# Second layer norm statistics moved to accumulator outputs, the Scalar engine and GpSimd; router bias moved into the matmul; routing stages rescheduled

A Trainium2 kernel in raw Bass, reviewed for correctness before it was run.

## The reference

~~~python
import numpy as np
import jax
import jax.numpy as jnp
def _softmax(x, axis=-1):
    return jax.nn.softmax(x, axis=axis)
def _gelu(x):
    return jax.nn.gelu(x, approximate=True)
def _silu(x):
    return jax.nn.silu(x)
def _sigmoid(x):
    return jax.nn.sigmoid(x)
def _layernorm(x, axis=-1, eps=1e-05):
    m = jnp.mean(x, axis=axis, keepdims=True)
    v = jnp.var(x, axis=axis, keepdims=True)
    return (x - m) / jnp.sqrt(v + eps)
def _scatter_add(tgt, idx, src, axis=0):
    return tgt.at[idx].add(src)
def _segment_sum(src, seg, n):
    return jax.ops.segment_sum(src, seg, n)
kernel_name = 'mk_adj_ffn_d1_adj_r2_d3022d'
def setup_inputs(seed: int=0):
    np.random.seed(seed)
    _w = jnp.asarray
    def _rec_inputs():
        import jax
        import jax.numpy as jnp
        _gk = jax.random.key(seed)
        x = -0.0005207 + 1.001 * jax.random.normal(jax.random.fold_in(_gk, 1), (2048, 128), jnp.float32)
        _w = (1.0 + jnp.arange(2048, dtype=jnp.float32)) ** (-0.5)
        _w = _w / _w.mean()
        _pij = jnp.clip(0.00195312 * _w[:, None] * _w[None, :], 0.0, 1.0)
        _a = jax.random.uniform(jax.random.fold_in(_gk, 2), (2048, 2048)) < _pij
        adj = _a.astype(jnp.int32)
        return (x, adj)
    x, adj = _rec_inputs()
    def _L0_gnn_setup():
        import jax, jax.numpy as jnp
        import numpy as np
        N = 4096
        D_IN = 128
        D_OUT = 128
        NEG_INF = -9000000000000000.0
        key = jax.random.key(seed)
        k1, k2, k3, k4 = jax.random.split(key, 4)
        node_features = jax.random.normal(k1, (N, D_IN), dtype=jnp.float32)
        adjacency_matrix = jax.random.randint(k2, (N, N), 0, 2, dtype=jnp.int32)
        W = jax.random.normal(k3, (D_OUT, D_IN), dtype=jnp.float32) / np.sqrt(D_IN)
        b_W = jnp.zeros((D_OUT,), dtype=jnp.float32)
        a_vec = jax.random.normal(k4, (2 * D_OUT,), dtype=jnp.float32) / np.sqrt(2 * D_OUT)
        b_a = jnp.zeros((1,), dtype=jnp.float32)
        return {'node_features': node_features, 'adjacency_matrix': adjacency_matrix, 'W': W, 'b_W': b_W, 'a_vec': a_vec, 'b_a': b_a}
    _L0_gnn_all = _L0_gnn_setup()
    _L0_gnn_in = {k: v for k, v in _L0_gnn_all.items() if k in ('W', 'b_W', 'a_vec', 'b_a')}
    del _L0_gnn_all
    def _L0_ffn_setup():
        import jax, jax.numpy as jnp
        import numpy as np
        D_IN, D_HID, D_OUT = (128, 256, 128)
        N_EXPERTS, TOP_K = (64, 2)
        B, S = (8, 2048)
        key = jax.random.key(seed)
        ks = jax.random.split(key, 8)
        scale_in = 1.0 / np.sqrt(D_IN)
        scale_hid = 1.0 / np.sqrt(D_HID)
        return {'x': jax.random.normal(ks[0], (B, S, D_IN), dtype=jnp.float32), 'Wr': jax.random.uniform(ks[1], (D_IN, N_EXPERTS), jnp.float32, -scale_in, scale_in), 'br': jax.random.uniform(ks[2], (N_EXPERTS,), jnp.float32, -scale_in, scale_in), 'W1': jax.random.uniform(ks[3], (N_EXPERTS, D_IN, D_HID), jnp.float32, -scale_in, scale_in), 'b1': jax.random.uniform(ks[4], (N_EXPERTS, D_HID), jnp.float32, -scale_in, scale_in), 'W2': jax.random.uniform(ks[5], (N_EXPERTS, D_HID, D_OUT), jnp.float32, -scale_hid, scale_hid), 'b2': jax.random.uniform(ks[6], (N_EXPERTS, D_OUT), jnp.float32, -scale_hid, scale_hid)}
    _L0_ffn_all = _L0_ffn_setup()
    _L0_ffn_in = {k: v for k, v in _L0_ffn_all.items() if k in ('Wr', 'br', 'W1', 'b1', 'W2', 'b2')}
    del _L0_ffn_all
    return {'x': x, 'adj': adj, 'L0_gnn_W': _L0_gnn_in['W'], 'L0_gnn_b_W': _L0_gnn_in['b_W'], 'L0_gnn_a_vec': _L0_gnn_in['a_vec'], 'L0_gnn_b_a': _L0_gnn_in['b_a'], 'L0_ffn_Wr': _L0_ffn_in['Wr'], 'L0_ffn_br': _L0_ffn_in['br'], 'L0_ffn_W1': _L0_ffn_in['W1'], 'L0_ffn_b1': _L0_ffn_in['b1'], 'L0_ffn_W2': _L0_ffn_in['W2'], 'L0_ffn_b2': _L0_ffn_in['b2']}
def reference(x, adj, L0_gnn_W, L0_gnn_b_W, L0_gnn_a_vec, L0_gnn_b_a, L0_ffn_Wr, L0_ffn_br, L0_ffn_W1, L0_ffn_b1, L0_ffn_W2, L0_ffn_b2):
    import jax
    import jax.numpy as jnp
    def _L0_gnn_ref(node_features, adjacency_matrix, W, b_W, a_vec, b_a):
        import jax, jax.numpy as jnp
        import numpy as np
        N = 4096
        D_IN = 128
        D_OUT = 128
        NEG_INF = -9000000000000000.0
        h = node_features @ W.T + b_W
        a1, a2 = (a_vec[:D_OUT], a_vec[D_OUT:])
        e = (h @ a1)[:, None] + (h @ a2)[None, :] + b_a[0]
        e = jnp.where(e > 0, e, 0.2 * e)
        scores = jnp.where(adjacency_matrix > 0, e, jnp.float32(NEG_INF))
        attention = jax.nn.softmax(scores, axis=1)
        h_prime = attention @ h
        return h_prime
    def _L0_ffn_ref(x, Wr, br, W1, b1, W2, b2):
        import jax, jax.numpy as jnp
        import numpy as np
        D_IN, D_HID, D_OUT = (128, 256, 128)
        N_EXPERTS, TOP_K = (64, 2)
        B, S = (8, 2048)
        Bx, Sx, D = x.shape
        xf = x.reshape(-1, D)
        T = xf.shape[0]
        E = Wr.shape[1]
        logits = xf @ Wr + br
        topk_logits, topk_idx = jax.lax.top_k(logits, TOP_K)
        gates = jax.nn.softmax(topk_logits, axis=1)
        combine = jnp.zeros((T, E), xf.dtype).at[jnp.arange(T)[:, None], topk_idx].add(gates)
        out = jnp.zeros((T, W2.shape[-1]), xf.dtype)
        for e in range(E):
            h = jax.nn.relu(xf @ W1[e] + b1[e])
            y = h @ W2[e] + b2[e]
            out = out + combine[:, e:e + 1] * y
        return out.reshape(Bx, Sx, -1)
    x = x + _L0_gnn_ref(_layernorm(x, axis=-1), adj, L0_gnn_W, L0_gnn_b_W, L0_gnn_a_vec, L0_gnn_b_a)
    x = x + _L0_ffn_ref(_layernorm(x, axis=-1)[None], L0_ffn_Wr, L0_ffn_br, L0_ffn_W1, L0_ffn_b1, L0_ffn_W2, L0_ffn_b2)[0]
    return x
_drawn_inputs = setup_inputs
def setup_inputs(seed=0):
    import zlib
    import numpy as np
    out = dict(_drawn_inputs(seed))
    spreads = {'L0_gnn_b_W': (0.0, 0.1)}
    factors = {'L0_ffn_b1': 4.594}
    for name, (base, spread) in spreads.items():
        noise = np.random.default_rng([zlib.crc32(name.encode()), seed]).standard_normal(out[name].shape)
        drawn = base * np.exp(spread * noise) if base else spread * noise
        out[name] = jnp.asarray(drawn.astype(out[name].dtype))
    for name, factor in factors.items():
        out[name] = (out[name] * factor).astype(out[name].dtype)
    return out
~~~

## The kernel before

This version passed the check below.

Parts that the change does not touch are left out, as marked.

~~~python
from contextlib import ExitStack
import concourse.bass as bass
from concourse import mybir
def build(nc, x, adj, weights, biases, w1, b1, w2, b2, out):
    F32, BF16, I32, U32 = mybir.dt.float32, mybir.dt.bfloat16, mybir.dt.int32, mybir.dt.uint32
    ALU, ACT = mybir.AluOpType, mybir.ActivationFunctionType
    AX = mybir.AxisListType
    P = 128
    N, D = x.shape
    T = N // P
    E = b2.shape[0]
    HID = w2.shape[2] * P
    HB = HID // P
    TOPK = 2
    GRP = 4
    START = [0, 4, 8, 10, 12, 14, 15, T]
    NG = len(START) - 1
    SIZE = [START[q + 1] - START[q] for q in range(NG)]
    SLOT = [0, GRP, 0, 2, GRP, GRP + 2, GRP + 3]
    COUNTED = 2
    LAST = [START[q + 1] - 1 for q in range(NG)]
    PLACED = [(0, 0, 8), (0, 1, 9), (0, 2, 10), (0, 3, 11), (1, 4, 12), (1, 5, 13), (1, 6, 13), (1, 7, 14), (2, 8, 15)]
    LNS = [(t, t + 2) for t in range(0, T - 2, 2)] + [(T - 2, T - 1), (T - 1, T)]
    CB = 4
    ROW = D + 2
    ID_COL, GATE_COL = D, D + 1
    NB = TOPK * N // P + 1
    NG2 = (NB + 1) // 2
    STRIDE = N + 2
    DUMP = TOPK * N
    PAIRS = NB + E - 1
    UH, UY, UG = 4, 2, 8
    UW, RING, LATE = 4, 48, 4
    PACK = 4
    WORDS = -(-PAIRS // PACK)
    TAB = PACK * WORDS
    assert TOPK * E == P and TAB <= P and NB <= 64 and E <= 64
    EPS = 1e-5
    SLOPE = 0.2
    PENALTY = 2.0 ** 53
    HIGHEST = 3.0e38
    MAGIC = 1.5 * 2.0 ** 23
    ROUND = (P - 1) / (2.0 * P)
    AHEAD = 3
    ctx = ExitStack()
    with ctx:
        def sb(name, shape, dt=F32):
            return ctx.enter_context(nc.sbuf_tensor(name, shape, dt))
        def sem(name):
            return ctx.enter_context(nc.semaphore(name))
        table = nc.dram_tensor("table", (E * STRIDE + TOPK * P, ROW), I32, kind="Internal").ap()
        result = nc.dram_tensor("result", (DUMP + E + TOPK * P, D), F32, kind="Internal").ap()
        HEAD = 8
        arena = sb("arena", [P, HEAD * HID + 12 * N + 2 * T])
        def carver(at):
            def carve(width, *dims):
                view = arena[:, at[0]:at[0] + width]
# ... lines 58 to 130 left out
        expo = sb("expo", [P, T])
        wts = sb("wts", [P, 2 * D + E + 4])
        w_s, wt_s, wr_s = wts[:, 0:D], wts[:, D:2 * D + 1], wts[:, 2 * D + 1:2 * D + 1 + E]
        a_s, bw_c = wts[:, 2 * D + 1 + E:2 * D + 3 + E], wts[:, 2 * D + 3 + E:2 * D + 4 + E]
        a_sum = sb("a_sum", [P, 1])
        bss = sb("bss", [P, D + 1 + E])
        hbias, br_s = bss[:, 0:D + 1], bss[:, D + 1:D + 1 + E]
        b2_s = sb("b2_s", [TOPK * E, D])
        st = sb("st", [P, T, 6])
        mv = sb("mv", [P, T, 2])
        ve = sb("ve", [P, T])
        rstd = sb("rstd", [P, T])
        st2, mv2, ve2, rstd2 = st, mv, ve, rstd
        tneg = sb("tneg", [P, T])
        r8 = sb("r8", [P, T])
        c_lo = sb("c_lo", [P, T])
        rinv = sb("rinv", [P, T])
        lg = sb("lg", [P, GRP, E])
        top8 = sb("top8", [P, GRP, 8])
        idx8 = sb("idx8", [P, GRP, 8], U32)
        idxf = sb("idxf", [P, T, TOPK])
        hot = sb("hot", [P, TOPK, 2 * GRP, E])
        both = sb("both", [P, 2 * GRP, E], BF16)
        cnt = sb("cnt", [P, COUNTED + 1, E], BF16)
        cnt_t = sb("cnt_t", [P, 2, E], BF16)
        rk = sb("rk", [P, TOPK, GRP, E])
        rank = sb("rank", [P, TOPK, GRP])
        pos = sb("pos", [P, T, TOPK], I32)
        gd = sb("gd", [P, GRP])
        ge = sb("ge", [P, GRP])
        gs = sb("gs", [P, GRP])
        gate = sb("gate", [P, TOPK, T])
        nm2 = sb("nm2", [P, T])
        bank = [ctx.enter_context(nc.psum_tensor(f"bank{i}", [P, 512], F32)) for i in range(8)]
        OB, M0, M1 = bank[4:6], bank[6], bank[7]
        LB, RB = [M0] * (NG - 1) + [bank[1]], [M1] * (NG - 1) + [bank[2]]
# ... lines 167 to 202 left out
        s_pen = sem("s_pen")
        s_z = sem("s_z")
        s_s8 = sem("s_s8")
        s_rv = sem("s_rv")
        s_lo = sem("s_lo")
        s_low = sem("s_low")
        s_lk = sem("s_lk")
        s_pt = sem("s_pt")
        s_ea = sem("s_ea")
        s_o = sem("s_o")
        s_ri = sem("s_ri")
        s_x1 = sem("s_x1")
        s_st2 = sem("s_st2")
        s_mv2 = sem("s_mv2")
        s_ve2 = sem("s_ve2")
        s_rstd2 = sem("s_rstd2")
        s_row = sem("s_row")
        s_x2t = sem("s_x2t")
        s_x2s = sem("s_x2s")
        s_lgp = sem("s_lgp")
        s_lg = sem("s_lg")
        s_dve = sem("s_dve")
        s_gd = sem("s_gd")
        s_ge = sem("s_ge")
        s_gate = sem("s_gate")
        s_both = sem("s_both")
# ... lines 229 to 291 left out
        def _(sp):
            xt = x.rearrange("(p t) d -> p t d", p=P)
            for c in range(4):
                sp.dma_start(xs[:, 4 * c:4 * c + 4, :], xt[:, 4 * c:4 * c + 4, :]).then_inc(d_x[c], 16)
            for k in range(TOPK):
                sp.dma_start(b2_s[k * E:(k + 1) * E, :], b2).then_inc(d_bias, 16)
# ... lines 298 to 323 left out
            for c in range(4):
                sp.wait_ge(s_f2, c + 1)
                sp.dma_start(ot[:, 4 * c:4 * c + 4, :], xs[:, 4 * c:4 * c + 4, :]).then_inc(d_out, 16)
            sp.wait_ge(d_out, 64)
        @block.gpsimd
        def _(pool):
            def link(ins, n=[0]):
                n[0] += 1
                ins.then_inc(s_pl, 1)
# ... lines 333 to 348 left out
            pool.iota(ids[:, :, :], pattern=[[1, T], [N, TOPK]], base=0, channel_multiplier=T)
            link(pool.iota(pidx_i[:, :], pattern=[[1, 1]], base=0, channel_multiplier=1))
            pool.tensor_copy(iota_p[:, :], iota_i[:, :])
            pool.tensor_copy(pidx[:, :], pidx_i[:, :])
# ... lines 353 to 355 left out
            for c in range(4):
                pool.wait_ge(s_stat, c + 1)
                ct = slice(4 * c, 4 * c + 4)
                pool.tensor_tensor(rstd[:, ct], ve[:, ct], expo[:, ct], ALU.pow).then_inc(s_rstd, 1)
                pool.wait_ge(s_rstd, c + 1)
                pool.tensor_tensor(nm2[:, ct], nm2[:, ct], rstd[:, ct], ALU.mult).then_inc(s_nm, 1)
                if c == 0:
                    load(1)
            load(2)
            load(3)
            def rstd_of(i):
                t0, t1 = LNS[i]
                pool.wait_ge(s_ve2, i + 1)
                pool.tensor_tensor(rstd2[:, t0:t1], ve2[:, t0:t1], expo[:, t0:t1], ALU.pow).then_inc(s_rstd2, 1)
                pool.wait_ge(s_rstd2, i + 1)
                pool.tensor_tensor(nm2[:, t0:t1], nm2[:, t0:t1], rstd2[:, t0:t1], ALU.mult).then_inc(s_nm2, 1)
            def counts(q):
                pool.wait_ge(s_both, q + 1)
                b = both[:, kept(q), :]
                acc = cnt[:, q, :]
                for g in range(SIZE[q] - 1):
                    link(pool.tensor_tensor(cnt_t[:, g % 2, :], acc, b[:, g, :], ALU.add))
                    acc = cnt_t[:, g % 2, :]
                pool.tensor_tensor(cnt[:, q + 1, :], acc, b[:, SIZE[q] - 1, :], ALU.add).then_inc(s_cnt, 1)
            def place(q, t):
                pool.wait_ge(s_pos, q + 1)
                for k in range(TOPK):
                    pool.indirect_dma_start(table[:, :], bass.IndirectOffsetOnAxis(pos[:, t, k:k + 1], 0),
                                            rows_out[:, t, k, :].bitcast(I32), None).then_inc(d_put, 16)
            load(4)
            pool.tensor_copy(before_f[0:E, :], before[0:E, 0:E])
            pool.tensor_copy(upto_f[0:E, :], upto[0:E, 0:E])
            pool.tensor_scalar(upto_h[0:E, :], upto[0:E, 0:E], 0.5, None, ALU.mult)
            pool.tensor_scalar(part[:, :], iota_p[0:E, :], -1.0 / P, ROUND, ALU.mult, ALU.add)
            pool.tensor_scalar(first_row[:, :], pidx[0:E, :], float(STRIDE), -0.5, ALU.mult, ALU.add)
            pool.memset(turn_e[:, :], -1.0)
            pool.iota(steps_i[:, 0:TAB], pattern=[[1, TAB]], base=int(MAGIC), channel_multiplier=-1)
            pool.iota(steps_i[:, TAB:TAB + NB], pattern=[[1, NB]], base=int(MAGIC), channel_multiplier=0)
            link(pool.iota(steps_i[:, TAB + NB:TAB + NB + NG2], pattern=[[P, NG2]], base=0, channel_multiplier=1))
            pool.affine_select(out=turn_e[:, :], in_=turn_e[:, :], compare_op=ALU.not_equal, fill=RING - 1.0,
                               base=1 - RING, pattern=[[1, 1]], channel_multiplier=1)
            pool.tensor_copy(steps[:, :], steps_i[:, :]).then_inc(s_tri, 1)
            pool.wait_ge(s_tri, 1)
            for s in range(T):
                if s + 5 < T:
                    load(s + 5)
                if s >= 4 and s % 2 == 0:
                    rstd_of(s // 2 - 2)
                for q in range(COUNTED):
                    if s == LAST[q] + 4:
                        counts(q)
                for q, t, at in PLACED:
                    if s == at:
                        place(q, t)
            rstd_of(6)
            place(2, 9)
            rstd_of(7)
            for t in (10, 11):
                place(3, t)
            rstd_of(8)
            for q in range(4, NG):
                for t in range(START[q], START[q + 1]):
                    place(q, t)
            pool.wait_ge(s_rows, 1)
            pool.wait_ge(s_pad, 1)
            pool.indirect_dma_start(table[:, :], bass.IndirectOffsetOnAxis(pad_at[:, 0:1], 0),
                                    padrow[0:E, 0, :].bitcast(I32), None).then_inc(d_put, 16)
            pool.wait_ge(s_gidx, 1)
            pool.wait_ge(d_tail, 16)
# ... lines 425 to 434 left out
            for b in range(NB):
# ... lines 436 to 439 left out
                else:
                    pairs_through = pool.value_load(rtab[:, b:b + 1], min_val=1, max_val=PAIRS)
                    pool.wait_ge(e_acc, pairs_through)
                    pool.nop(nofuse=True)
                    pool.tensor_scalar(y_all[:, b, :], y_all[:, b, :], slot_gate[:, b:b + 1], None, ALU.mult).then_inc(e_gated, 1)
                    pool.wait_ge(e_gated, b + 1)
                pool.indirect_dma_start(result[:, :], bass.IndirectOffsetOnAxis(slot_id[:, b:b + 1], 0),
                                        y_all[:, b, :], None).then_inc(e_put, 16)
        @block.scalar
        def _(act):
            act.dma_start(wts[:, :], weights).then_inc(d_wts, 16)
            act.dma_start(bss[:, :], biases.to_broadcast([P, D + 1 + E])).then_inc(d_bss, 16)
            act.wait_ge(d_wts, 16)
            act.activation(a2rep[:, :], a_s[:, 1:2].to_broadcast([P, P]), ACT.Copy)
            act.activation(bwrep[:, :], bw_c[:, 0:1].to_broadcast([P, P]), ACT.Copy)
            act.activation(a_sum[:, :], a_s[:, 0:1], ACT.Identity, bias=a_s[:, 1:2]).then_inc(s_prep, 1)
            def scale(c):
                act.wait_ge(s_nm, c + 1)
                for t in range(4 * c, 4 * c + 4):
                    ins = act.activation(xh[:, t, :], xs[:, t, :], ACT.Identity, bias=nm2[:, t:t + 1], scale=rstd[:, t:t + 1])
                ins.then_inc(s_norm, 1)
            def trow_evac(b):
                act.wait_ge(s_tr, b + 1)
                act.activation(trow[:, 512 * b:512 * b + 512], bank[b][:, :], ACT.Copy, scale=-1.0).then_inc(s_trs, 1)
            scale(0)
            act.wait_ge(s_wa, 1)
            act.wait_ge(d_bss, 16)
            act.activation(a2w[:, :], bank[4][:, 0:P], ACT.Copy)
            act.activation(wt_s[:, D:D + 1], bank[5][:, 0:1], ACT.Copy)
            act.activation(hbias[:, D:D + 1], bank[6][:, 0:1], ACT.Identity, bias=hbias[:, D:D + 1]).then_inc(s_was, 1)
            act.wait_ge(s_was, 1)
            act.activation(lift[:, :], hbias[:, D:D + 1], ACT.Copy, scale=1.0 - SLOPE).then_inc(s_lift, 1)
            scale(1)
            scale(2)
# ... lines 474 to 479 left out
            def h_evac(c):
                act.wait_ge(s_h, c + 1)
                act.activation(h[:, 2 * c:2 * c + 2, 0:D + 1],
                               bank[4 + c % 4][:, 0:2 * (D + 1)].rearrange("p (t d) -> p t d", t=2), ACT.Copy).then_inc(s_hs, 1)
            def slope(t0, t1):
                act.wait_ge(s_hs, t1 // 2)
                act.activation(s8[:, t0:t1], h[:, t0:t1, D], ACT.Identity, bias=lift[:, 0:1], scale=1.0 - SLOPE).then_inc(s_s8, 1)
            h_evac(0)
            h_evac(1)
# ... lines 489 to 492 left out
            def scores(t):
# ... lines 494 to 496 left out
                    slope(4, T)
                if t in (0, 4):
                    act.wait_ge(s_s8, 1 + t // 4)
                act.wait_ge(s_z, t + 1)
                act.activation(r8[:, t:t + 1], tneg[:, t:t + 1], ACT.Relu, bias=s8[:, t:t + 1], scale=SLOPE - 1.0).then_inc(s_rv, 1)
                act.wait_ge(s_rv, t + 1)
                act.activation(c_lo[:, t:t + 1], tneg[:, t:t + 1], ACT.Identity, bias=r8[:, t:t + 1], scale=-SLOPE).then_inc(s_lo, 1)
                act.wait_ge(s_lo, t + 1)
                act.activation(low(t), z_r[:, t % 3, :], ACT.Identity, bias=c_lo[:, t:t + 1], scale=SLOPE).then_inc(s_low, 1)
            def evac(t):
                for b in range(4):
                    for q in range(NG):
                        if b == 2 and t == LAST[q] + 2:
                            route_a(q)
                    act.wait_ge(s_pt, 4 * t + b + 1)
                    if t >= 2:
                        act.wait_ge(s_o, t - 1)
                    act.activation(pt_r[:, t % 2, CB * b:CB * b + CB, :].rearrange("p c i -> p (c i)"),
                                   bank[b][:, :], ACT.Exp, scale=-1.0).then_inc(s_ea, 1)
            def norm(t):
                act.wait_ge(s_nm2, t // 2 + 1 if t < T - 1 else T // 2 + 1)
                act.activation(rows_out[:, t, :, 0:D],
                               xs[:, t, :].rearrange("p (k d) -> p k d", k=1).to_broadcast([P, TOPK, D]),
                               ACT.Identity, bias=nm2[:, t:t + 1], scale=rstd2[:, t:t + 1]).then_inc(s_row, 1)
            def route_a(q):
                act.wait_ge(s_x2t, q + 1)
                n = SIZE[q] * P
                act.activation(x2T[:, 0:n], LB[q][:, 0:n], ACT.Copy).then_inc(s_x2s, 1)
            def route_b(q):
                n = SIZE[q]
                act.wait_ge(s_gd, q + 1)
                act.activation(ge[:, 0:n], gd[:, 0:n], ACT.Exp).then_inc(s_ge, 1)
            for s in range(T):
                scores(s)
                if s == 1:
                    act.wait_ge(s_rows, 1)
                    act.dma_start(table[E * STRIDE:E * STRIDE + TOPK * P, :].rearrange("(p j) w -> p (j w)", j=TOPK),
                                  padrow[:, 1:1 + TOPK, :].rearrange("p j w -> p (j w)").bitcast(I32)).then_inc(d_tail, 16)
                if s >= 4 and s % 2 == 0:
                    norm(s - 4)
                    norm(s - 3)
                if s >= 1:
                    evac(s - 1)
                for q in range(NG):
                    if s == LAST[q] + 4:
                        route_b(q)
            norm(T - 4)
            norm(T - 3)
            evac(T - 1)
            norm(T - 2)
            route_a(5)
            route_b(4)
            norm(T - 1)
            route_b(5)
            route_a(6)
            route_b(6)
            for b0, b1_ in ((0, 16), (16, NB)):
                act.activation(y_all[:, b0:b1_, :],
                               ident[:, :].rearrange("p (b d) -> p b d", b=1).to_broadcast([P, b1_ - b0, D]), ACT.Copy, scale=0.0).then_inc(s_zero, 1)
            act.wait_ge(s_tp, 6)
            act.activation(b1p[:, :, :], b1_at.rearrange("p (b i) -> p b i", b=HB), ACT.Copy).then_inc(s_b1, 1)
            def x_evac(g):
                act.wait_ge(e_xt, g + 1)
                act.activation(xT_all[:, 2 * P * g:2 * P * g + 2 * P].rearrange("p (h j i) -> p h j i", h=2, j=2),
                               xp(g).rearrange("p (j h i) -> p h j i", h=2, j=2), ACT.Copy).then_inc(e_xts, 1)
            def relu(p):
                act.wait_ge(e_h, p + 1)
                act.activation(hT[:, p % UH, 0, :], hp(p, 0), ACT.Relu, bias=b1p[:, 0, p:p + 1]).then_inc(e_ha, 1)
            def fetch(p):
                if RING <= p < E and (p - RING) % LATE == 0:
                    act.wait_ge(d_late1[(p - RING) // LATE], 16)
                if p >= UW:
# ... lines 569 to 589 left out
        def _(dve):
            chain = [0]
            def link(ins):
                chain[0] += 1
                ins.then_inc(s_dve, 1)
                dve.wait_ge(s_dve, chain[0])
            def stats(c):
# ... lines 597 to 603 left out
                dve.tensor_scalar(nm2[:, 4 * c:4 * c + 4], mv[:, 4 * c:4 * c + 4, 0], -1.0, None, ALU.mult)
                dve.tensor_scalar(ve[:, 4 * c:4 * c + 4], mv[:, 4 * c:4 * c + 4, 1], EPS, None, ALU.add).then_inc(s_stat, 1)
            def xT_evac(b):
                dve.wait_ge(s_xT, b + 1)
# ... lines 608 to 632 left out
            def penalty(t):
                dve.wait_ge(d_adj[t % 4], 16 * (t // 4 + 1))
                if t >= 2:
                    dve.wait_ge(s_z, t - 1)
                dve.tensor_scalar(pen[:, t % 2, :], adj_r[:, t % 4, :], 0, PENALTY, ALU.is_le, ALU.mult).then_inc(s_pen, 1)
            def scores(t):
                if t == 0:
# ... lines 640 to 642 left out
                dve.wait_ge(s_pen, t + 1)
                dve.tensor_tensor_reduce(out=z_r[:, t % 3, :], in0=pen[:, t % 2, :], in1=trow[:, :], scale=1.0,
                                         scalar=HIGHEST, op0=ALU.add, op1=ALU.min, accum_out=tneg[:, t:t + 1]).then_inc(s_z, 1)
            def leaky(t):
                dve.wait_ge(s_low, t + 1)
                z = z_r[:, t % 3, :]
                dve.scalar_tensor_tensor(z, z, tneg[:, t:t + 1], low(t), ALU.subtract, ALU.min).then_inc(s_lk, 1)
            def residual(t):
                dve.wait_ge(s_o, t + 1)
                dve.reciprocal(rinv[:, t:t + 1], OB[t % 2][:, D + 1:D + 2]).then_inc(s_ri, 1)
                dve.wait_ge(s_ri, t + 1)
                if t == 0:
                    dve.wait_ge(s_lifted, 1)
                dve.scalar_tensor_tensor(xs[:, t, :], OB[t % 2][:, 0:D], rinv[:, t:t + 1], xs[:, t, :],
                                         ALU.mult, ALU.add).then_inc(s_x1, 1)
                dve.wait_ge(s_x1, t + 1)
                dve.bn_stats(st2[:, t, :], xs[:, t, :]).then_inc(s_st2, 1)
                dve.wait_ge(s_st2, t + 1)
                dve.bn_aggr(mv2[:, t, :], st2[:, t, :]).then_inc(s_mv2, 1)
                for i, (t0, t1) in enumerate(LNS):
                    if t == t1 - 1:
                        dve.wait_ge(s_mv2, t1)
                        dve.tensor_scalar(nm2[:, t0:t1], mv2[:, t0:t1, 0], -1.0, None, ALU.mult)
                        dve.tensor_scalar(ve2[:, t0:t1], mv2[:, t0:t1, 1], EPS, None, ALU.add).then_inc(s_ve2, 1)
            def top2(q):
                n = SIZE[q]
                dve.wait_ge(s_lgp, q + 1)
                dve.tensor_tensor(lg[:, 0:n, :], LB[q][:, 0:n * E].rearrange("p (g e) -> p g e", g=n),
                                  br_s[:, :].rearrange("p (g e) -> p g e", g=1).to_broadcast([P, n, E]), ALU.add).then_inc(s_lg, 1)
                dve.wait_ge(s_lg, q + 1)
                for g in range(n):
                    ins = dve.max(top8[:, g, :], lg[:, g, :])
                link(ins)
                dve.tensor_tensor(gd[:, 0:n], top8[:, 0:n, 1], top8[:, 0:n, 0], ALU.subtract).then_inc(s_gd, 1)
                for g in range(n):
                    ins = dve.max_index(idx8[:, g, :], top8[:, g, :], lg[:, g, :])
                link(ins)
                rows = slice(START[q], START[q + 1])
                link(dve.tensor_copy(idxf[:, rows, :], idx8[:, 0:n, 0:TOPK]))
                if q >= COUNTED:
                    dve.wait_ge(s_cnt, min(q // 2, COUNTED))
                link(dve.tensor_tensor(hot[:, :, kept(q), :],
                                       iota_e[:, :].rearrange("p (k g e) -> p k g e", k=1, g=1).to_broadcast([P, TOPK, n, E]),
                                       idxf[:, rows, :].rearrange("p g (k e) -> p k g e", e=1).to_broadcast([P, TOPK, n, E]), ALU.is_equal))
                dve.tensor_tensor(both[:, kept(q), :], hot[:, 0, kept(q), :], hot[:, 1, kept(q), :], ALU.add).then_inc(s_both, 1)
            def place(q):
                n = SIZE[q]
                rows = slice(START[q], START[q + 1])
                dve.wait_ge(s_ge, q + 1)
                link(dve.tensor_scalar(gs[:, 0:n], ge[:, 0:n], 1.0, None, ALU.add))
                link(dve.reciprocal(gate[:, 0, rows], gs[:, 0:n]))
                dve.tensor_tensor(gate[:, 1, rows], ge[:, 0:n], gate[:, 0, rows], ALU.mult).then_inc(s_gate, 1)
                dve.wait_ge(s_rk, q + 1)
                link(dve.tensor_tensor(rk[:, :, 0:n, :],
                                       RB[q][:, 0:n * E].rearrange("p (k g e) -> p k g e", k=1, g=n).to_broadcast([P, TOPK, n, E]),
                                       hot[:, :, kept(q), :], ALU.mult))
# ... lines 699 to 701 left out
                dve.scalar_tensor_tensor(pos[:, rows, :].rearrange("p g k -> p k g"), idxf[:, rows, :].rearrange("p g k -> p k g"), float(STRIDE),
                                         rank[:, :, 0:n], ALU.mult, ALU.add).then_inc(s_pos, 1)
            def base(q):
                dve.wait_ge(s_b2, q + 1)
                xq = xs[:, 4 * q:4 * q + 4, :].rearrange("p g d -> p (g d)")
                dve.tensor_tensor(xq, xq, bank[q][:, :], ALU.add).then_inc(s_base, 1)
            xT_evac(0)
            penalty(0)
# ... lines 710 to 718 left out
            for c in range(4):
                xc = xs[:, 4 * c:4 * c + 4, :]
                ins = dve.tensor_tensor(xc, xc, hbias[:, 0:D].rearrange("p (t d) -> p t d", t=1).to_broadcast([P, 4, D]), ALU.add)
            ins.then_inc(s_lifted, 1)
            scores(0)
            for s in range(1, T):
                scores(s)
                if s + 1 < T:
                    penalty(s + 1)
                if s >= 3:
                    residual(s - 3)
                leaky(s - 1)
                if s == T - 1:
                    residual(T - 3)
                for q in range(NG):
                    if s == LAST[q] + 4:
                        top2(q)
                    if s == LAST[q] + 5:
                        place(q)
            leaky(T - 1)
            place(3)
            residual(T - 2)
            top2(4)
            residual(T - 1)
            place(4)
            top2(5)
            place(5)
            top2(6)
            place(6)
            c_e, side_e, w_e = (num[:, k:k + 1] for k in range(3))
# ... lines 749 to 751 left out
            dve.wait_ge(s_tp, 1)
            dve.tensor_scalar(halves[:, :], M0[0:E, 0:1], 0.5, MAGIC, ALU.mult, ALU.add).then_inc(s_half, 1)
            dve.tensor_scalar(pad_at[:, :], M0[0:E, 0:1], first_row[:, :], None, ALU.add).then_inc(s_pad, 1)
            dve.wait_ge(s_half, 1)
            dve.tensor_scalar(edge[0:E, :], halves[:, :], MAGIC, 2.0 / P, ALU.subtract, ALU.mult).then_inc(s_edge, 1)
            dve.tensor_scalar(c_e, halves[:, :], 2.0, -2.0 * MAGIC, ALU.mult, ALU.add)
            dve.tensor_scalar(side_e, halves[:, :], 2.0, P - 2.0 * MAGIC, ALU.mult, ALU.add)
            dve.tensor_scalar(w_e, halves[:, :], -1.0, MAGIC + STRIDE // 2, ALU.mult, ALU.add).then_inc(s_num, 1)
            dve.wait_ge(s_tp, 2)
            dve.tensor_scalar(mark[:, :], ends, MAGIC, None, ALU.add).then_inc(s_mark, 1)
            dve.wait_ge(s_mark, 1)
            dve.wait_ge(s_num, 1)
# ... lines 764 to 767 left out
            dve.wait_ge(s_frac, 1)
            dve.tensor_scalar(in_block, part[:, :], frac[:, :], None, ALU.is_le).then_inc(s_where, 1)
            dve.tensor_scalar(r_blk[0:E, :], pair_of, last_e, None, ALU.is_gt)
            dve.tensor_scalar(r_slot[:, :], pair_of, last_e, turn_e[:, :], ALU.is_gt, ALU.mult).then_inc(s_step, 1)
            dve.wait_ge(s_step, 1)
            dve.tensor_scalar(r_lo[0:E, :], pair_of, last_e, side_e, ALU.is_gt, ALU.mult)
            dve.tensor_scalar(r_hi[0:E, :], pair_of, first_e, c_e, ALU.is_ge, ALU.mult)
            dve.scalar_tensor_tensor(r_hot[:, :], pair_of, first_e, r_blk[0:E, :], ALU.is_ge, ALU.subtract).then_inc(s_step, 1)
            dve.wait_ge(s_tp, 3)
            dve.tensor_tensor(gidx, M1[:, 0:NG2], slot_at, ALU.add).then_inc(s_gidx, 1)
            dve.scalar_tensor_tensor(rtab, iota_b[0:1, :], 1.0, M1[0:1, P:P + NB], ALU.add, ALU.add)
            dve.wait_ge(s_tp, 4)
            dve.tensor_copy(words, coded.rearrange("p (k i) -> p k i", k=2)).then_inc(s_tab, 1)
            dve.wait_ge(s_tp, 5)
            lo, hi = (sides[:, k * P:k * P + TAB] for k in range(2))
            dve.tensor_scalar(above, lo, sidx[:, :], None, ALU.is_le).then_inc(s_above, 1)
            dve.wait_ge(s_above, 1)
            dve.scalar_tensor_tensor(mask, hi, sidx[:, :], above, ALU.is_gt, ALU.mult).then_inc(s_mask, 1)
            dve.wait_ge(s_mask, 1)
            def relu(p):
                dve.wait_ge(e_h, p + 1)
                dve.tensor_scalar(hT[:, p % UH, 1, :], hp(p, 1), b1p[:, 1, p:p + 1], 0.0, ALU.add, ALU.max).then_inc(e_hb, 1)
            def gather(p, b):
                dve.wait_ge(e_y, p + 1)
                if p:
                    dve.wait_ge(e_acc, p)
                y = y_all[:, bass.ds(b, 1), :].rearrange("p b d -> p (b d)")
                dve.scalar_tensor_tensor(y, yp(p), mask[:, p:p + 1], y, ALU.mult, ALU.add).then_inc(e_acc, 1)
            dve.wait_ge(s_zero, 2)
            dve.wait_ge(s_tab, 1)
# ... lines 798 to 821 left out
            dve.wait_ge(e_acc, PAIRS)
            dve.tensor_scalar(y_all[:, NB - 1, :], y_all[:, NB - 1, :], slot_gate[:, NB - 1:NB], None, ALU.mult).then_inc(e_last, 1)
            for q in range(4):
                base(q)
            dve.wait_ge(s_base, 4)
            for c in range(2):
                dve.wait_ge(d_z[c], 16)
                ct = slice(8 * c, 8 * c + 8)
                dve.tensor_tensor(xs[:, ct, :], zl[:, 0, ct, :], xs[:, ct, :], ALU.add).then_inc(s_f1, 1)
            for c in range(4):
                dve.wait_ge(d_z[2 + c], 16)
                dve.wait_ge(s_f1, c // 2 + 1)
                ct = slice(4 * c, 4 * c + 4)
                dve.tensor_tensor(xs[:, ct, :], zl[:, 1, ct, :], xs[:, ct, :], ALU.add).then_inc(s_f2, 1)
        @block.tensor
        def _(pe):
            pe.wait_ge(s_prep, 1)
            pe.matmul(bank[4][:, 0:P], w_s[:, :], a2rep[:, :], start=True, stop=True)
            pe.matmul(bank[5][:, 0:1], w_s[:, :], a_s[:, 0:1], start=True, stop=True)
            pe.matmul(bank[6][:, 0:1], bwrep[:, :], a_sum[:, :], start=True, stop=True).then_inc(s_wa, 1)
            pe.wait_ge(s_const, 1)
            def turn_x(b):
# ... lines 844 to 855 left out
            def scores_row(b):
                xT_ready(b)
                pe.matmul(bank[b][:, :], a2w[:, :], xhT[:, 512 * b:512 * b + 512], start=True, stop=True).then_inc(s_tr, 1)
            def project(b):
                xT_ready(b)
# ... lines 861 to 879 left out
            def turn(t):
                pe.wait_ge(s_lk, t + 1)
                for b in range(4):
                    if t == 0:
                        pe.wait_ge(s_trs, b + 1)
                    else:
                        pe.wait_ge(s_ea, 4 * (t - 1) + b + 1)
                    for c in range(CB):
                        j = CB * b + c
                        ins = pe.transpose(bank[b][:, P * c:P * c + P], z_r[:, t % 3, P * j:P * j + P], ident[:, :])
                    ins.then_inc(s_pt, 1)
            def attend(t):
                if t >= 2:
                    pe.wait_ge(s_x1, t - 1)
                for q in range(NG):
                    if t == LAST[q] + 2:
                        route_a(q)
                for j in range(T):
                    b = j // CB
                    for q in range(NG):
                        if j == T // 4 and t == LAST[q] + 2:
                            route_b(q)
                    if j % CB == 0:
                        pe.wait_ge(s_ea, 4 * t + b + 1)
                    ins = pe.matmul(OB[t % 2][:, 0:D + 2], pt_r[:, t % 2, j, :], h[:, j, :], start=(j == 0), stop=(j == T - 1))
                ins.then_inc(s_o, 1)
            def route_a(q):
                pe.wait_ge(s_row, START[q + 1])
                if q == NG - 1:
                    pe.wait_ge(s_ea, 4 * T)
                elif q >= 1:
                    pe.wait_ge(s_lg, q)
                for g in range(SIZE[q]):
                    ins = pe.transpose(LB[q][:, P * g:P * g + P], rows_out[:, START[q] + g, 0, 0:D], ident[:, :])
                ins.then_inc(s_x2t, 1)
            def route_b(q):
                pe.wait_ge(s_x2s, q + 1)
                for g in range(SIZE[q]):
                    ins = pe.matmul(LB[q][:, E * g:E * g + E], x2T[:, P * g:P * g + P], wr_s[:, :], start=True, stop=True)
                ins.then_inc(s_lgp, 1)
            def earlier(q):
                c = min(q, COUNTED)
                return [cnt[:, c, :]] + [both[:, SLOT[p] + j, :] for p in range(c, q) for j in range(SIZE[p])]
            def route_c(q):
                pe.wait_ge(s_both, q + 1)
                if q >= 1:
                    pe.wait_ge(s_cnt, min(q, COUNTED))
                    if q < NG - 1:
                        pe.wait_ge(s_pos, q)
                for g in range(SIZE[q]):
                    rows = [(before, both[:, SLOT[q] + g, :])]
                    rows += [(ones, c) for c in earlier(q)]
                    rows += [(ones, both[:, SLOT[q] + j, :]) for j in range(g)]
                    for n, (lt, r) in enumerate(rows):
                        ins = pe.matmul(RB[q][:, E * g:E * g + E], lt[:, :], r, start=(n == 0), stop=(n == len(rows) - 1))
                ins.then_inc(s_rk, 1)
            for s in range(T):
                turn(s)
                attend(s)
                for q in range(NG):
                    if s == LAST[q] + 3:
                        route_c(q)
            route_a(5)
            route_c(4)
            route_b(5)
            route_a(6)
            route_b(6)
            route_c(5)
            route_c(6)
            pe.wait_ge(s_set, 1)
            pe.wait_ge(s_rows, 1)
            total = earlier(NG)
            for n, c in enumerate(total):
                pe.matmul(M0[0:E, 0:1], c, ones[:, 0:1], start=(n == 0), stop=False)
            pe.matmul(M0[0:E, 0:1], ones_f[0:1, 0:E], half[:, :], start=False, stop=True).then_inc(s_tp, 1)
            pe.wait_ge(s_tri, 1)
            pe.wait_ge(s_edge, 1)
            pe.matmul(ends[:, 0:1], before_f[:, :], edge[:, :], start=True, stop=True)
            pe.matmul(ends[:, 1:2], upto_f[:, :], edge[:, :], start=True, stop=True)
            pe.matmul(ends[:, 2:3], upto_h[:, :], edge[:, :], start=True, stop=True).then_inc(s_tp, 1)
            pe.wait_ge(s_where, 1)
            pe.matmul(M1[:, 0:NG2], ones_f[:, :], w_later, start=True, stop=False)
            pe.matmul(M1[:, 0:NG2], in_block, w_here, start=False, stop=True)
            pe.matmul(M1[0:1, P:P + NB], ones_f[0:E - 1, 0:1], w_done[0:E - 1, :], start=True, stop=True).then_inc(s_tp, 1)
            pe.wait_ge(s_step, 1)
            for j in range(PACK):
# ... lines 966 to 973 left out
            pe.matmul(sides[:, P:P + TAB], side[:, :], r_hi[:, :], start=True, stop=False)
            pe.matmul(sides[:, P:P + TAB], wide[:, :], r_blk[0:E, :], start=False, stop=True).then_inc(s_tp, 1)
            for b in range(HB):
                ins = pe.matmul(b1_at[:, b * TAB:(b + 1) * TAB], b1_s[:, b * P:(b + 1) * P], r_hot[:, :], start=True, stop=True)
# ... lines 978 to 1035 left out
def kernel(**inputs):
# ... lines 1037 to 1056 left out
    aps = [nc.dram_tensor(f"in_{k}", v.shape, mybir.dt.from_np(v.dtype), kind="ExternalInput").ap() for k, v in arrays.items()]
    out = nc.dram_tensor("out", a["x"].shape, mybir.dt.float32, kind="ExternalOutput").ap()
# ... lines 1059 to 1062 left out
~~~

## The change

The change takes work off the Vector engine in the attention loop. The residual instruction now also gives the row sum, a Square activation on the Scalar engine gives the sum of squared deviations, and GpSimd turns both into mean and variance for the second layer norm. The router bias is added by a one-row matmul that opens the accumulation group, so `max` and `max_index` read the logits straight from PSUM and the `lg` copy goes away. Norms, routing, counting and placing of the first groups move about one trip later, through `NORMED`, `LATER` and `PLACED`, to leave room for the longer chain.

~~~diff
--- before.py
+++ after.py
@@ -18,9 +18,11 @@
     SIZE = [START[q + 1] - START[q] for q in range(NG)]
     SLOT = [0, GRP, 0, 2, GRP, GRP + 2, GRP + 3]
     COUNTED = 2
     LAST = [START[q + 1] - 1 for q in range(NG)]
-    PLACED = [(0, 0, 8), (0, 1, 9), (0, 2, 10), (0, 3, 11), (1, 4, 12), (1, 5, 13), (1, 6, 13), (1, 7, 14), (2, 8, 15)]
+    PLACED = [(0, 0, 9), (0, 1, 10), (0, 2, 11), (0, 3, 12), (1, 4, 13), (1, 5, 14), (1, 6, 14), (1, 7, 15), (2, 8, 15)]
+    NORMED = [(5 + 2 * i, 2 * i) for i in range(5)] + [(14, 10)]
+    LATER = [LAST[q] + 1 if q < 3 else LAST[q] for q in range(NG)]
     LNS = [(t, t + 2) for t in range(0, T - 2, 2)] + [(T - 2, T - 1), (T - 1, T)]
     CB = 4
     ROW = D + 2
     ID_COL, GATE_COL = D, D + 1
@@ -139,14 +141,16 @@
         st = sb("st", [P, T, 6])
         mv = sb("mv", [P, T, 2])
         ve = sb("ve", [P, T])
         rstd = sb("rstd", [P, T])
-        st2, mv2, ve2, rstd2 = st, mv, ve, rstd
+        ve2, rstd2 = ve, rstd
+        total = sb("total", [P, T])
+        spread = sb("spread", [P, T])
+        off = sb("off", [P, D])
         tneg = sb("tneg", [P, T])
         r8 = sb("r8", [P, T])
         c_lo = sb("c_lo", [P, T])
         rinv = sb("rinv", [P, T])
-        lg = sb("lg", [P, GRP, E])
         top8 = sb("top8", [P, GRP, 8])
         idx8 = sb("idx8", [P, GRP, 8], U32)
         idxf = sb("idxf", [P, T, TOPK])
         hot = sb("hot", [P, TOPK, 2 * GRP, E])
@@ -211,10 +215,9 @@
         s_ea = sem("s_ea")
         s_o = sem("s_o")
         s_ri = sem("s_ri")
         s_x1 = sem("s_x1")
-        s_st2 = sem("s_st2")
-        s_mv2 = sem("s_mv2")
+        s_spread = sem("s_spread")
         s_ve2 = sem("s_ve2")
         s_rstd2 = sem("s_rstd2")
         s_row = sem("s_row")
         s_x2t = sem("s_x2t")
@@ -364,8 +367,11 @@
             load(2)
             load(3)
             def rstd_of(i):
                 t0, t1 = LNS[i]
+                pool.wait_ge(s_spread, t1)
+                pool.tensor_scalar(nm2[:, t0:t1], total[:, t0:t1], -1.0 / D, None, ALU.mult)
+                pool.tensor_scalar(ve2[:, t0:t1], spread[:, t0:t1], 1.0 / D ** 3, EPS, ALU.mult, ALU.add).then_inc(s_ve2, 1)
                 pool.wait_ge(s_ve2, i + 1)
                 pool.tensor_tensor(rstd2[:, t0:t1], ve2[:, t0:t1], expo[:, t0:t1], ALU.pow).then_inc(s_rstd2, 1)
                 pool.wait_ge(s_rstd2, i + 1)
                 pool.tensor_tensor(nm2[:, t0:t1], nm2[:, t0:t1], rstd2[:, t0:t1], ALU.mult).then_inc(s_nm2, 1)
@@ -401,9 +407,9 @@
                     load(s + 5)
                 if s >= 4 and s % 2 == 0:
                     rstd_of(s // 2 - 2)
                 for q in range(COUNTED):
-                    if s == LAST[q] + 4:
+                    if s == LATER[q] + 4:
                         counts(q)
                 for q, t, at in PLACED:
                     if s == at:
                         place(q, t)
@@ -505,15 +511,21 @@
                 act.activation(low(t), z_r[:, t % 3, :], ACT.Identity, bias=c_lo[:, t:t + 1], scale=SLOPE).then_inc(s_low, 1)
             def evac(t):
                 for b in range(4):
                     for q in range(NG):
-                        if b == 2 and t == LAST[q] + 2:
+                        if b == 2 and t == LATER[q] + 2:
                             route_a(q)
+                    if t >= T - 2 and b == 2:
+                        deviation(t - 1 if t < T - 1 else T - 2)
                     act.wait_ge(s_pt, 4 * t + b + 1)
                     if t >= 2:
                         act.wait_ge(s_o, t - 1)
                     act.activation(pt_r[:, t % 2, CB * b:CB * b + CB, :].rearrange("p c i -> p (c i)"),
                                    bank[b][:, :], ACT.Exp, scale=-1.0).then_inc(s_ea, 1)
+            def deviation(t):
+                act.wait_ge(s_x1, t + 1)
+                act.activation(off[:, :], xs[:, t, :], ACT.Square, bias=total[:, t:t + 1], scale=-float(D),
+                               accum_out=spread[:, t:t + 1]).then_inc(s_spread, 1)
             def norm(t):
                 act.wait_ge(s_nm2, t // 2 + 1 if t < T - 1 else T // 2 + 1)
                 act.activation(rows_out[:, t, :, 0:D],
                                xs[:, t, :].rearrange("p (k d) -> p k d", k=1).to_broadcast([P, TOPK, D]),
@@ -531,22 +543,26 @@
                 if s == 1:
                     act.wait_ge(s_rows, 1)
                     act.dma_start(table[E * STRIDE:E * STRIDE + TOPK * P, :].rearrange("(p j) w -> p (j w)", j=TOPK),
                                   padrow[:, 1:1 + TOPK, :].rearrange("p j w -> p (j w)").bitcast(I32)).then_inc(d_tail, 16)
-                if s >= 4 and s % 2 == 0:
-                    norm(s - 4)
-                    norm(s - 3)
+                if s >= 3:
+                    deviation(s - 3)
+                for at, t in NORMED:
+                    if s == at:
+                        norm(t)
+                        norm(t + 1)
                 if s >= 1:
                     evac(s - 1)
                 for q in range(NG):
-                    if s == LAST[q] + 4:
+                    if s == LATER[q] + 4:
                         route_b(q)
             norm(T - 4)
             norm(T - 3)
             evac(T - 1)
             norm(T - 2)
             route_a(5)
             route_b(4)
+            deviation(T - 1)
             norm(T - 1)
             route_b(5)
             route_a(6)
             route_b(6)
@@ -653,31 +669,20 @@
                 dve.wait_ge(s_ri, t + 1)
                 if t == 0:
                     dve.wait_ge(s_lifted, 1)
                 dve.scalar_tensor_tensor(xs[:, t, :], OB[t % 2][:, 0:D], rinv[:, t:t + 1], xs[:, t, :],
-                                         ALU.mult, ALU.add).then_inc(s_x1, 1)
-                dve.wait_ge(s_x1, t + 1)
-                dve.bn_stats(st2[:, t, :], xs[:, t, :]).then_inc(s_st2, 1)
-                dve.wait_ge(s_st2, t + 1)
-                dve.bn_aggr(mv2[:, t, :], st2[:, t, :]).then_inc(s_mv2, 1)
-                for i, (t0, t1) in enumerate(LNS):
-                    if t == t1 - 1:
-                        dve.wait_ge(s_mv2, t1)
-                        dve.tensor_scalar(nm2[:, t0:t1], mv2[:, t0:t1, 0], -1.0, None, ALU.mult)
-                        dve.tensor_scalar(ve2[:, t0:t1], mv2[:, t0:t1, 1], EPS, None, ALU.add).then_inc(s_ve2, 1)
+                                         ALU.mult, ALU.add, accum_out=total[:, t:t + 1]).then_inc(s_x1, 1)
             def top2(q):
                 n = SIZE[q]
                 dve.wait_ge(s_lgp, q + 1)
-                dve.tensor_tensor(lg[:, 0:n, :], LB[q][:, 0:n * E].rearrange("p (g e) -> p g e", g=n),
-                                  br_s[:, :].rearrange("p (g e) -> p g e", g=1).to_broadcast([P, n, E]), ALU.add).then_inc(s_lg, 1)
-                dve.wait_ge(s_lg, q + 1)
                 for g in range(n):
-                    ins = dve.max(top8[:, g, :], lg[:, g, :])
+                    ins = dve.max(top8[:, g, :], LB[q][:, E * g:E * g + E])
                 link(ins)
                 dve.tensor_tensor(gd[:, 0:n], top8[:, 0:n, 1], top8[:, 0:n, 0], ALU.subtract).then_inc(s_gd, 1)
                 for g in range(n):
-                    ins = dve.max_index(idx8[:, g, :], top8[:, g, :], lg[:, g, :])
-                link(ins)
+                    ins = dve.max_index(idx8[:, g, :], top8[:, g, :], LB[q][:, E * g:E * g + E])
+                ins.then_inc(s_lg, 1)
+                dve.wait_ge(s_lg, q + 1)
                 rows = slice(START[q], START[q + 1])
                 link(dve.tensor_copy(idxf[:, rows, :], idx8[:, 0:n, 0:TOPK]))
                 if q >= COUNTED:
                     dve.wait_ge(s_cnt, min(q // 2, COUNTED))
@@ -730,11 +735,11 @@
                 leaky(s - 1)
                 if s == T - 1:
                     residual(T - 3)
                 for q in range(NG):
-                    if s == LAST[q] + 4:
+                    if s == LATER[q] + 4:
                         top2(q)
-                    if s == LAST[q] + 5:
+                    if s == LATER[q] + 5:
                         place(q)
             leaky(T - 1)
             place(3)
             residual(T - 2)
@@ -891,14 +896,14 @@
             def attend(t):
                 if t >= 2:
                     pe.wait_ge(s_x1, t - 1)
                 for q in range(NG):
-                    if t == LAST[q] + 2:
+                    if t == LATER[q] + 2:
                         route_a(q)
                 for j in range(T):
                     b = j // CB
                     for q in range(NG):
-                        if j == T // 4 and t == LAST[q] + 2:
+                        if j == T // 4 and t == LATER[q] + 2:
                             route_b(q)
                     if j % CB == 0:
                         pe.wait_ge(s_ea, 4 * t + b + 1)
                     ins = pe.matmul(OB[t % 2][:, 0:D + 2], pt_r[:, t % 2, j, :], h[:, j, :], start=(j == 0), stop=(j == T - 1))
@@ -913,10 +918,13 @@
                     ins = pe.transpose(LB[q][:, P * g:P * g + P], rows_out[:, START[q] + g, 0, 0:D], ident[:, :])
                 ins.then_inc(s_x2t, 1)
             def route_b(q):
                 pe.wait_ge(s_x2s, q + 1)
-                for g in range(SIZE[q]):
-                    ins = pe.matmul(LB[q][:, E * g:E * g + E], x2T[:, P * g:P * g + P], wr_s[:, :], start=True, stop=True)
+                n = SIZE[q]
+                pe.matmul(LB[q][:, 0:n * E].rearrange("p (g e) -> p g e", g=n), ones_f[0:1, :],
+                          br_s[0:1, :].rearrange("p (g e) -> p g e", g=1).to_broadcast([1, n, E]), start=True, stop=False)
+                for g in range(n):
+                    ins = pe.matmul(LB[q][:, E * g:E * g + E], x2T[:, P * g:P * g + P], wr_s[:, :], start=False, stop=g == n - 1)
                 ins.then_inc(s_lgp, 1)
             def earlier(q):
                 c = min(q, COUNTED)
                 return [cnt[:, c, :]] + [both[:, SLOT[p] + j, :] for p in range(c, q) for j in range(SIZE[p])]
@@ -936,9 +944,9 @@
             for s in range(T):
                 turn(s)
                 attend(s)
                 for q in range(NG):
-                    if s == LAST[q] + 3:
+                    if s == LATER[q] + 3:
                         route_c(q)
             route_a(5)
             route_c(4)
             route_b(5)
@@ -947,10 +955,9 @@
             route_c(5)
             route_c(6)
             pe.wait_ge(s_set, 1)
             pe.wait_ge(s_rows, 1)
-            total = earlier(NG)
-            for n, c in enumerate(total):
+            for n, c in enumerate(earlier(NG)):
                 pe.matmul(M0[0:E, 0:1], c, ones[:, 0:1], start=(n == 0), stop=False)
             pe.matmul(M0[0:E, 0:1], ones_f[0:1, 0:E], half[:, :], start=False, stop=True).then_inc(s_tp, 1)
             pe.wait_ge(s_tri, 1)
             pe.wait_ge(s_edge, 1)
~~~

## The check

The check is the build for the chip, then a run in the instruction-level simulator with its race detector on. The run must end, and the outputs must be finite and agree with the reference within bounds. The ways it can end:

A. it passes
B. a data race: two accesses to the same memory (SBUF, PSUM or DRAM) that nothing orders, a PSUM bank conflict among them
C. a semaphore race: a wait that different increments can meet, or an increment or clear that is not ordered with a wait and can change what the wait sees
D. deadlock or hang: instructions wait on each other for ever, whether the build finds the cycle, the simulator stops, or the run times out
E. NaN or inf turns up in an output or on the way
F. wrong values: finite, but they differ from the reference by more than the check allows
G. a read of memory that was never written or still holds another tile's data, or an access out of bounds
H. the build refuses the kernel: no space, an operand or instruction that the hardware rules do not allow, or a check of the builder such as low-precision accumulation
I. the chip stops the program with an error

## The review, before the run

**Numerics.** `deviation` squares `total - 128*x`, so its accumulator holds D²·Σ(x−mean)² = D³·var. `rstd_of` multiplies by `1.0 / D ** 3` and adds EPS, and `nm2` is `-total/D`. Values near 2e6 are harmless in fp32. The residual's accumulator is a sum.

**Statistics chain.** DVE writes `xs[:, t]` and `total[:, t]` and raises `s_x1`. ACT waits for `s_x1 >= t + 1` and raises `s_spread`. Pool waits for `s_spread >= t1`, then raises `s_ve2`, `s_rstd2` and `s_nm2`. Pool's read of `total` is ordered through ACT; the old `norm` already read `xs` through such a two-step chain. The new Pool writes to `nm2` and `rstd` follow ACT's first-norm reads, because those precede `deviation` on ACT. `s_ve2` now has Pool as its only producer.

**Counts.** `deviation` runs for 0..12 in the loop, 13 in `evac(14)`, 14 in `evac(15)`, then 15, which is 16 in order. `NORMED` gives rows 0..11 and the tail gives 12..15, also in order. `PLACED` still has nine entries, so the DMA total is unchanged.

**Deadlock, with LATER = [4, 8, 10, 11, 13, 14, 15].** PE runs `route_a` for groups 0..4 in `attend` 6, 10, 12, 13, 15. The rows needed (4, 8, 10, 12, 14) come from ACT at s = 7, 11, 13, 14 and after the loop, each before the matching `evac`.
- Tightest is `attend(13)`: `route_a(3)` needs `s_lg >= 3` from `top2(2)` at DVE s=14. That needs only `route_b(2)` in `attend(12)`, so there is no cycle.
- ACT s=14 needs `rstd_of(5)`. Pool reaches it after `place(1, 4)`, which needs DVE `place(1)` at s=13. That needs ACT `route_b(1)` at s=12 and PE `route_c(1)` after s=11.
- `evac(15)` waits for `residual(14)`, which needs only `attend(14)` and `place(3)`.

**Group order on DVE.** At s=15 the loop meets q=2 before q=3, so `place(2)` precedes `top2(3)`. Reuse of `gd`, `ge`, `rk` and the `hot` slots therefore stays behind the old reads.

**PSUM bank M0.** `s_lg` now rises on the last `max_index`, the final DVE read of `LB[q]`. PE's next `route_a` waits for it. The later M0 total follows `route_c(5)`, which waits for `s_both >= 6`. Each DVE instruction has one PSUM tensor.

**Bias matmul.** The start matmul covers columns 0..n·64 on all partitions and sets their written bits. The following `start=False` matmuls add per slice. The PSUM page of the Trainium skill gives this rule, and says the last-matmul flag has no observable effect. Output is at most 256 columns and K=1 is already used with `ones_f`.

**Doubtful: `ones_f` on PE.** The old code first read it after `pe.wait_ge(s_set, 1)` and `pe.wait_ge(s_rows, 1)`; `route_b(0)` now reads it earlier. Its initialisation is not shown. ACT waits for `s_rows` at s=1, and PE depends on Pool and DVE through `s_row` and `s_lk`, so prologue work on any compute engine is ordered. Only a late write would break it. `br_s` is covered by ACT's `d_bss` wait.

**Least trusted: scratch `off`.** Every `deviation` overwrites it on ACT. Loop trips are separated by ACT's own `s_rv` wait, and the last pairs by `s_nm2`. Between `deviation(12)` and `deviation(13)` only two Exp instructions stand, with no wait covering the first. Nobody reads `off`, and ACT is a strict FIFO, so the two writes should count as ordered. Against that, `penalty` does take a same-engine wait before reusing `pen`.

**Build.** Removed semaphores and `lg` have no visible remaining use. The new tiles need less space than `lg` released. The PE local `total` is gone.

Chances: A 64%, B 17%, C 1%, D 4%, E 1%, F 4%, G 2%, H 6%, I 1%.
Forecast: A

## The result

The version failed with a data race.

~~~text
RaceCondition: Single-core race (core 0)
WRITE(off) without proper synchronization with prior op WRITE(off) which is Activation instruction #173, but this WRITE is only synchronized with Activation instructions through #171.
Prior Instruction I-1371 : ACT Activation wait:S[s_x1]>=13 out=[dt.float32@off_set:[[128, 128], [1, 128]], dt.float32@spread_set+12:[[16, 128], [1, 1]]] in=[dt.float32@xs_set+1536:[[2048, 128], [1, 128]], dt.float32@total_set+12:[[16, 128], [1, 1]], -128, 0] func=ActivationFunctionType.Square  update:S[s_spread]++1
Current Instruction I-1379 : ACT Activation wait:S[s_x1]>=14 out=[dt.float32@off_set:[[128, 128], [1, 128]], dt.float32@spread_set+13:[[16, 128], [1, 1]]] in=[dt.float32@xs_set+1664:[[2048, 128], [1, 128]], dt.float32@total_set+13:[[16, 128], [1, 1]], -128, 0] func=ActivationFunctionType.Square  update:S[s_spread]++1
~~~

## The repair

A later version passed the same check. Against the failing version:

~~~diff
--- before.py
+++ after.py
@@ -517,18 +517,20 @@
                     if t >= T - 2 and b == 2:
                         deviation(t - 1 if t < T - 1 else T - 2)
                     act.wait_ge(s_pt, 4 * t + b + 1)
                     if t >= 2:
                         act.wait_ge(s_o, t - 1)
                     act.activation(pt_r[:, t % 2, CB * b:CB * b + CB, :].rearrange("p c i -> p (c i)"),
                                    bank[b][:, :], ACT.Exp, scale=-1.0).then_inc(s_ea, 1)
             def deviation(t):
                 act.wait_ge(s_x1, t + 1)
+                if t:
+                    act.wait_ge(s_spread, t)
                 act.activation(off[:, :], xs[:, t, :], ACT.Square, bias=total[:, t:t + 1], scale=-float(D),
                                accum_out=spread[:, t:t + 1]).then_inc(s_spread, 1)
             def norm(t):
                 act.wait_ge(s_nm2, t // 2 + 1 if t < T - 1 else T // 2 + 1)
                 act.activation(rows_out[:, t, :, 0:D],
                                xs[:, t, :].rearrange("p (k d) -> p k d", k=1).to_broadcast([P, TOPK, D]),
                                ACT.Identity, bias=nm2[:, t:t + 1], scale=rstd2[:, t:t + 1]).then_inc(s_row, 1)
             def route_a(q):
                 act.wait_ge(s_x2t, q + 1)
~~~

## Why

**The fault.** Every call of `deviation` writes its elementwise result to one shared scratch tile: `act.activation(off[:, :], xs[:, t, :], ACT.Square, ...`. The failing version has only one wait there, `act.wait_ge(s_x1, t + 1)`. That orders the read of `xs` and `total` behind the Vector engine, and for the failing pair it does not reach back to the previous write of `off`.

**Which trips.** The tool's operands name them. The prior instruction reads `xs_set+1536` (12·128) and waits for `s_x1` >= 13, so it is `deviation(12)`. The current one reads `xs_set+1664` (13·128) and waits for 14, so it is `deviation(13)`.

**Why only this pair.** In the loop, `deviation(s - 3)` runs once per trip. The next trip's `scores` makes ACT wait for its own later instructions (`act.wait_ge(s_rv, t + 1)`, `act.wait_ge(s_lo, t + 1)`). The tool states what is finished as "through" a number, so such a wait also covers the older write of `off`.

At s=15 the pattern changes:
- `scores(15)` issues Relu, waits `s_rv`, issues the `c_lo` Identity, waits `s_lo`, and issues the `low` Identity.
- `deviation(12)` follows.
- No `NORMED` entry has 15, so no `norm` stands there.
- `evac(14)` issues the Exp for b=0 and b=1, then calls `deviation(13)` at b=2, because `t >= T - 2 and b == 2`.

No wait in between reaches back to `deviation(12)`:
- `s_pt` for t=14 follows `s_lk` >= 15, which rests on the `low` Identity of `scores(14)`.
- `s_o` >= 13 is `attend(12)`.
- `s_x1` >= 14 is `residual(13)`, which needs `attend(13)`, which needs the Exps of `evac(13)`.

All of these are older ACT work. The newest ACT instruction known to be complete is the `c_lo` Identity of `scores(15)`, through `s_lo`. If the tool numbers engine instructions only, that is #171, the `low` Identity is #172 and the Square is #173, which fits the message.

**The later pairs.** `deviation(14)` in `evac(15)` comes after `norm(12)`. That waits for `s_nm2` >= 7, which follows `rstd_of(6)`, which waits for `s_spread` >= 14. `deviation(15)` comes after `norm(14)`, with `s_nm2` >= 8 behind `s_spread` >= 15. Both are ordered.

**The repair.** It adds `if t:` and `act.wait_ge(s_spread, t)`. Each `deviation` raises `s_spread` once on completion, and they run in order 0 to 15. The wait with t=13 therefore needs thirteen increments, which are `deviation(0)` to `deviation(12)`. The second write of `off` then starts after the first has completed. ACT waits only for work that it has already issued, so no cycle arises.

This is a real ordering edge, so it removes the race that the tool names. For the other trips it repeats an ordering that already existed. All other lines of the hunk are context.

**What is settled.** The wait is the only difference, and the later version passed. The rest of the change (bias matmul, PSUM logits, `LATER`, `PLACED`, statistics on GpSimd) therefore needed no repair under this check. The failing run stopped at the race, so it shows nothing about the output values of that version. A second `off` buffer chosen by `t % 2` would probably also have separated this pair; not run.

## On a chip

Probably only the checker objects: no printed line reads `off`, both writers are on ScalarE, and their accumulators go to different columns of `spread`. The Trainium skill's PSUM page calls the ScalarE queue strict FIFO, and nothing shown measures two unsynchronised writes by that engine to one tile. Harm on a chip is therefore not shown.

## The review in hindsight

The review found the exact place and chose another letter. It wrote that between `deviation(12)` and `deviation(13)` "only two Exp instructions stand, with no wait covering the first". It then closed the suspicion with "Nobody reads `off`, and ACT is a strict FIFO, so the two writes should count as ordered", and gave B 17%.

That step assumed that queue order on one engine counts as ordering for the race detector, and that a value nobody reads cannot race. No printed ScalarE line supports either assumption. The check names two accesses to the same memory that nothing orders; it asks neither for two engines nor for a reader.

The code pointed the other way. The review itself cited `penalty`, where the Vector engine takes `dve.wait_ge(s_z, t - 1)` before it overwrites `pen`, which its own earlier instruction read. On ACT, `scores` waits on `s_rv` and `s_lo` between its own instructions. Setting `deviation` beside these shows one reused tile without such a wait.

The other suspicions raised no failure under this check, among them the pairs covered by `s_rv` and `s_nm2`; the repaired version passed with those lines unchanged.

## What to carry to other kernels

A scratch output that nobody reads still has writers, and here the race detector reported two unordered writes although one engine issued both. When an instruction with a fixed scratch tile is called from several places, list its calls in issue order and name, for each neighbouring pair, the wait that covers the earlier one. Loop trips may be ordered by an unrelated wait that is missing where one trip, here the last, makes a second call. The edge added here was a wait on the instruction's own completion semaphore at the count of earlier calls; check that only those calls raise it, and in that order.
